# A change to a kernel

A Trainium2 kernel in raw Bass. Each change is traced through the code before it is run; then its result is given, and at the end why.

## The kernel

This version passes the check below. Parts that the changes do not touch are left out, as marked.

~~~python
import concourse.bass as bass
from concourse import mybir
from contextlib import ExitStack
def gnn_two_layers(nc, x, src_t, dst_t, etype_t, weight_t, dst_c, edge_cols,
                   we1, be1, we2, be2, wn1, bn1, wn2, bn2, w_rel, b_rel, out):
    f32, bf16, i32, u32 = mybir.dt.float32, mybir.dt.bfloat16, mybir.dt.int32, mybir.dt.uint32
    ALU, ACT, AX = mybir.AluOpType, mybir.ActivationFunctionType, mybir.AxisListType
    ds = bass.ds
    P = 128
    NPAD, D = x.shape
    TPG = 7
    NG = NPAD // (P * TPG)
    NTILE = NG * TPG
    TC = 4
    CH = TC * P
    NCH = src_t.shape[1] // TC
    NROW = dst_c.shape[0]
    NPAIR = NCH // 2
    SL = 4
    W = 32
    EA = edge_cols.shape[1] // 2
    H1 = we2.shape[0]
    H2 = wn2.shape[0]
    QR = H1 + H2
    R = w_rel.shape[0]
    RANGE_AT = 4
    MAXPASS = (NPAD + W - 1) // W
    TOP = NPAD - W
    KEY = W + 2
    EPS = 1e-5
    SUP = 16
    NSUP = NCH // SUP
    FED_ROWS = P // SUP
    FED_AT = 13
    NQ = (NCH + SL - 1) // SL
    assert NG % 2 == 0 and NCH % 2 == 0 and NCH > 2 * SL and TC * H1 == P and 2 * H2 == P and 2 * EA == P and 3 * W <= P
    assert NQ % 2 == 0 and W == 32
# ... lines 38 to 44 stand in the diff
    ctx = ExitStack()
    with ctx:
        def sb(name, shape, dt=f32):
            return ctx.enter_context(nc.sbuf_tensor(name, shape, dt))
        def sem(name):
            return ctx.enter_context(nc.semaphore(name))
        def slot_sems(name, n=SL):
            return [sem(f"{name}{k}") for k in range(n)]
# ... lines 53 to 56 left out
        zero_col = sb("zero_col", [P, 1])
# ... lines 58 to 70 left out
        iota_key = sb("iota_key", [P, R, W])
        row_i = sb("row_i", [3 * W, 1], i32)
        row_f = sb("row_f", [3 * W, 1])
        dst_f = sb("dst_f", [P, NCH * TC])
        late = sb("late", [P, 2 * NCH * TC])
        et_key = late[:, 0:NCH * TC]
# ... lines 77 to 81 left out
        base_c = sb("base_c", [P, NROW])
        base_i = sb("base_i", [P, NROW], i32)
        range_max = sb("range_max", [1, 1])
        range_i = sb("range_i", [1, 2], i32)
        passes_i = sb("passes_i", [1, 1], i32)
        res = sb("res", [P, NTILE, D])
        agg = sb("agg", [P, NPAD])
# ... lines 89 to 102 stand in the diff
        shared = sb("shared", [P, SL * TC * (EA + H1) + 2 * CH])
        hT = [sb("hT", [P, TPG * P]), shared[:, 0:TPG * P]]
        stats = sb("stats", [P, 2, TPG, 6])
        mv = sb("mv", [P, NTILE, 2])
        std = sb("std", [P, NTILE])
        rstd = sb("rstd", [P, NTILE])
        shift = sb("shift", [P, NTILE])
# ... lines 110 to 114 left out
        ea = [in_shared(TC * EA) for s in range(SL)]
        prow = [in_shared(TC * H1).rearrange("p (t o) -> p t o", o=H1) for s in range(SL)]
        msg1_sb, msg2_sb = (in_shared(CH) for _ in range(2))
# ... lines 118 to 123 stand in the diff
        et_w = [sb(f"et_w{s}", [P, TC, R]) for s in range(SL)]
        w_sums = [sb(f"w_sums{k}", [R, 2, W]) for k in range(2)]
# ... lines 126 to 131 stand in the diff
        h1_sb = sb("h1_sb", [P, P])
        h2_sb = sb("h2_sb", [P, 2 * P])
        tile_sums = sb("tile_sums", [P, D])
        fed_rows = h[2]
        fed_ids = [h[3].rearrange("p j d -> p (j d)")[0:1, k * P:(k + 1) * P].bitcast(i32) for k in range(2)]
        bank = [ctx.enter_context(nc.psum_tensor(f"bank{k}", [P, 512], f32)) for k in range(8)]
# ... lines 138 to 143 stand in the diff
        dstf_landed = sem("dstf_landed")
        range_step = sem("range_step")
        zeroed = sem("zeroed")
        ident_set = sem("ident_set")
        ramps_set = sem("ramps_set")
        fold_step = sem("fold_step")
        range_set = sem("range_set")
        range_stored = sem("range_stored")
        range_back = sem("range_back")
        prep_step, edges_set = sem("prep_step"), sem("edges_set")
        ids_landed, weight_landed = sem("ids_landed"), sem("weight_landed")
        passes_set = sem("passes_set")
# ... lines 156 to 167 stand in the diff
        pass_ready = sem("pass_ready")
        pass_step = sem("pass_step")
        idx_landed, ea_landed = slot_sems("idx_landed", 2), slot_sems("ea_landed")
# ... lines 171 to 176 stand in the diff
        msg2_biased, msg2_done = sem("msg2_biased"), sem("msg2_done")
        tiles_copied, agg_added = sem("tiles_copied"), sem("agg_added")
        idx1_landed, rows_landed = slot_sems("idx1_landed", 2), slot_sems("rows_landed")
        offsets_set, keys_set, hot1_built = sem("offsets_set"), sem("keys_set"), slot_sems("hot1_built")
        scattered, sums_copied = slot_sems("scattered"), slot_sems("sums_copied")
        projected, half_added, pair_added = slot_sems("projected", 2), sem("half_added"), slot_sems("pair_added", 2)
        pass1_ready, pass1_step = sem("pass1_ready"), sem("pass1_step")
        fed_ids_landed, fed_row_landed = sem("fed_ids_landed"), slot_sems("fed_row_landed", 2)
# ... lines 185 to 204 left out
        HALVES = ((0, 4), (4, TPG))
        SLOT_USES = [(NCH - s + SL - 1) // SL for s in range(SL)]
        HALF_USES = [(NPAIR + 1) // 2, NPAIR // 2]
        class Chunk:
            def __init__(self, m, quad, u):
                self.m, self.slot, q = m, u % SL, quad + u // SL
                self.quad = q
                self.i = q * SL + self.slot
                self.turn = m * SLOT_USES[self.slot] + q
                self.n = m * NCH + self.i
# ... lines 215 to 233 left out
        def group(t, g, n=1):
            return t[:, g * TPG:(g + n) * TPG, :]
        def banks_of(k, n):
            return bank[2 * (k % n)], bank[2 * (k % n) + 1]
        def tiles_of(ps, n):
            return ps[:, 0:n * P].rearrange("p (j d) -> p j d", d=P)
# ... lines 240 to 248 left out
        def all_quads(eng, m, step):
            with eng.Fori(0, NQ // 2 - 1) as two:
                for k in range(2):
                    for u in range(SL):
                        step(Chunk(m, two * 2 + k, u), k, m * (NQ // 2) + two)
            for k in range(2):
                for u in range(min(SL, NCH - (NQ - 2 + k) * SL)):
                    step(Chunk(m, NQ - 2 + k, u), k, m * (NQ // 2) + (NQ // 2 - 1))
# ... lines 257 to 264 left out
        def superchunks(eng, m, step):
            with eng.Fori(0, NSUP // 2) as two:
                for half in range(2):
                    for u in range(SUP):
                        quad = (half * SUP + u) // SL
                        step(Chunk(m, two * (2 * SUP // SL) + quad, u % SL), u, quad % 2,
                             m * (NQ // 2) + two * (SUP // SL) + quad // 2, Lone(m, two, half), Lone(m, two + half, 1 - half))
            for u in range(NCH - NSUP * SUP):
                quad = NSUP * SUP // SL + u // SL
                step(Chunk(m, quad, u % SL), u, quad % 2, m * (NQ // 2) + quad // 2, Lone(m, NSUP // 2, 0), None)
        def tiles_gathered(c, u, lone):
            if c.slot != FED_AT % SL:
# ... lines 277 to 294 stand in the diff
        def hold(eng):
            eng.nop(nofuse=True)
        def number_of_passes(eng):
            eng.wait_ge(passes_set, 1)
            return eng.value_load(passes_i[0:1, 0:1], min_val=1, max_val=MAXPASS)
        def window_start(eng, c):
            return eng.value_load(base_i[0:1, ds(c.i, 1)], min_val=0, max_val=TOP)
        def node_rows(t, group, n=1):
            return t[ds(group * (TPG * P), n * TPG * P), :].rearrange("(j p) d -> p j d", p=P)
# ... lines 304 to 310 left out
        def _(sp):
            def load_x(g):
                sp.dma_start(group(res, g), node_rows(x, g)).then_inc(x_landed[g], 16)
            def load_idx(quad, k, landed):
                if isinstance(quad, int) and quad == NQ - 1:
                    n = NCH * TC - quad * SL * TC
                else:
                    n = SL * TC
                sp.dma_start(idx[k][:, 0:n], src_t[:, ds(quad * (SL * TC), n)]).then_inc(landed[k], 16)
            for g in range(2):
                load_x(g)
            for there, source in w_node_parts:
                sp.dma_start(there, source).then_inc(node_consts_landed, 16)
            for g in range(2, 5):
                load_x(g)
            sp.dma_start(dst_rows[:, :, :], dst_c.rearrange("(q k) e -> q k e", q=QP)).then_inc(dst_landed, 16)
# ... lines 327 to 359 stand in the diff
                    sp.dma_start(ea[s][:, :], edge_cols[ds(c.i, 1), :, :].rearrange("c p n -> (c p) n")).then_inc(ea_landed[s], 16)
                    sp.wait_ge(hot_built[s], c.turn + 1)
# ... lines 362 to 388 stand in the diff
            for k in range(HB):
                sp.wait_ge(h_stored[k], 16 * ((NG - k + HB - 1) // HB))
            def load_ids(lone):
                sp.dma_start(fed_ids[lone.half], src_t[:, ds((lone.k * SUP + FED_AT) * TC, 1)].rearrange("p o -> o p"),
                             allow_slow_non_contiguous=True).then_inc(fed_ids_landed, 16)
            def feed(lone, piece):
                _, at = nc.values_load_multi_w_load_instructions(
                    fed_ids[lone.half][0:1, piece * FED_ROWS:(piece + 1) * FED_ROWS], engines=(sp.engine,),
                    min_val=0, max_val=NPAD - 1, skip_runtime_bounds_check_because="a source node's number is below the number of nodes")
                for k, row in enumerate(at):
                    p = piece * FED_ROWS + k
                    sp.dma_start(fed_rows[p:p + 1, lone.half, :], h_tab[ds(row, 1), :]).then_inc(fed_row_landed[lone.half], 16)
            def layer1_pass(m):
                FIRST = FED_AT - SUP + 1
                def step(c, u, k, two, lone, after):
                    if c.slot == 1 and not (after is None and u > NCH - NSUP * SUP - SL):
                        sp.wait_ge(rows_landed[0], 16 * TC * c.turn + 16 * TC)
                        hold(sp)
                        load_idx(c.quad + 1, 1 - k, idx1_landed)
                    if u == 5 and after:
                        load_ids(after)
                    if u - FIRST < SUP:
                        feed(lone, u - FIRST)
                    elif after:
                        if u == FIRST + SUP:
                            sp.wait_ge(fed_ids_landed, 16 * after.ids_turn + 16)
                            hold(sp)
                        feed(after, u - FIRST - SUP)
# ... lines 417 to 435 left out
        def _(pool):
# ... lines 437 to 442 left out
            pool.iota(iota_key_i[:, :, :], [[KEY, R], [1, W]], base=1, channel_multiplier=0).then_inc(ramps_set, 1)
# ... lines 444 to 451 left out
            def gather(c, k, two, table, rows_of, used, idx_there, landed, tiles=range(TC)):
                s = c.slot
                pool.wait_ge(used[s], c.turn + 1)
                hold(pool)
                pool.wait_ge(idx_there[k], 16 * two + 16)
                hold(pool)
                for t in tiles:
                    pool.indirect_dma_start(
# ... lines 460 to 475 stand in the diff
            def step1(c, u, k, two, lone, after):
                gather(c, k, two, h_tab, rows, scattered, idx1_landed, rows_landed, range(u == FED_AT, TC))
            with pool.Fori(0, passes) as m:
# ... lines 479 to 492 stand in the diff
                ins.then_inc(h_done, 1)
            def copy_hT(g):
                wait_if(act, pqr_ready, 2 * (g - 1))
                for a, (t0, t1) in enumerate(HALVES):
# ... lines 497 to 533 stand in the diff
            def copy_tile_sums(c):
                act.wait_ge(tiles_summed, c.n + 1)
                act.activation(tile_sums[:, :], ps_tiles[:, 0:D], ACT.Copy).then_inc(tiles_copied, 1)
            def relu_msg1(c):
                act.wait_ge(msg1_summed, c.n + 1)
                act.activation(msg1_sb[:, :], ps_msg1[:, :], ACT.Relu, bias=be2_col[:, 0:1]).then_inc(msg1_done, 1)
            def relu_msg2(c):
                act.wait_ge(msg2_biased, c.n + 1)
# ... lines 542 to 548 stand in the diff
                    copy_tile_sums(before2)
                if c:
# ... lines 551 to 558 stand in the diff
                act.activation(group(res, g)[:, t0:t1, :], tiles_of(banks_of(g, 3)[1], t1 - t0), ACT.Copy).then_inc(mid_copied, 1)
            act.wait_ge(res_done, NG)
            copy_mid(0)
            for g in range(NG + 1):
                if g + 1 < NG:
                    copy_mid(g + 1)
                if g < NG:
                    std_of(NG + g, g)
# ... lines 567 to 575 stand in the diff
                        act.wait_ge(projected[p.half], p.turn + 1)
                    act.wait_ge(scattered[c.slot], c.turn + 2)
                    act.activation(rel_sums[p.half][:, :, k, :],
                                   bank[c.slot][:, 0:RW].rearrange("p (r n) -> p r n", n=W), ACT.Copy)
                    act.activation(w_sums[p.half][:, k, :], bank[c.slot][0:R, RW:RW + W], ACT.Copy)\
                       .then_inc(sums_copied[c.slot], 1)
            with act.Fori(0, passes) as m:
                with act.Fori(0, NPAIR // 2) as quad:
                    for u in range(2):
                        copy_sums(Pair(m, quad, u))
                for u in range(NPAIR % 2):
# ... lines 587 to 593 stand in the diff
                ins.then_inc(stats_done, 1)
                dve.wait_ge(stats_done, n + 1)
                for j in range(TPG):
                    ins = dve.bn_aggr(mv[:, g * TPG + j, :], stats[:, g % 2, j, :])
                ins.then_inc(aggr_done, 1)
            def scales(n, g):
                there = slice(g * TPG, (g + 1) * TPG)
# ... lines 601 to 612 stand in the diff
                dve.tensor_reduce(most[:, :], dst_rows[:, :, :], AX.X, ALU.max).then_inc(range_set, 1)
                dve.wait_ge(range_set, 2)
                dve.tensor_tensor(most[:, :], most[:, :], least[:, :], ALU.subtract).then_inc(range_set, 1)
            def ramps():
                dve.wait_ge(ramps_set, 5)
                dve.tensor_copy(iota_key[:, :, :], iota_key_i[:, :, :])
                dve.tensor_copy(iota_f[:, :], iota_i[:, :])
                dve.tensor_copy(row_f[:, :], row_i[:, :]).then_inc(prep_step, 1)
# ... lines 621 to 625 left out
            def first_windows():
                dve.tensor_scalar_min(base_c[:, :], base0[:, :], float(TOP)).then_inc(pass_step, 1)
                dve.wait_ge(pass_step, 1)
                dve.tensor_copy(base_i[:, :], base_c[:, :]).then_inc(pass_ready, 1)
            def count_passes():
                dve.wait_ge(range_back, 32)
                dve.tensor_reduce(range_max[:, :], range_row[:, :], AX.X, ALU.max).then_inc(range_step, 1)
                dve.wait_ge(range_step, 1)
                dve.tensor_copy(range_i[:, 0:1], range_max[:, :]).then_inc(range_step, 1)
                dve.wait_ge(range_step, 2)
# ... lines 636 to 668 stand in the diff
                dve.tensor_scalar_min(base_c[:, :], base_f[:, :], float(TOP)).then_inc(step, 1)
                dve.wait_ge(step, steps + 2)
                dve.tensor_copy(base_i[:, :], base_c[:, :]).then_inc(ready, 1)
            def match_window(c):
                return dve.scalar_tensor_tensor(
# ... lines 674 to 690 stand in the diff
                match_window(c)
                dve.wait_ge(dst_wide_landed[s], 16 * c.turn + 16)
                hold(dve)
# ... lines 694 to 699 stand in the diff
            def add_chunk(c):
                start = window_start(dve, c)
                dve.wait_ge(chunk_summed, c.n + 1)
                dve.wait_ge(agg_added, c.n + 1)
                dve.tensor_tensor(agg[:, ds(start, W)], agg[:, ds(start, W)], ps_agg[:, 0:W], ALU.add).then_inc(agg_added, 1)
# ... lines 705 to 715 stand in the diff
                    bias_msg2(before)
# ... lines 717 to 723 stand in the diff
                t0, t1 = HALVES[0]
                there = group(res, g)[:, t0:t1, :]
                dve.wait_ge(agg_transposed, 2 * g + 1)
                dve.tensor_tensor(there, there, tiles_of(banks_of(g, 3)[0], t1 - t0), ALU.add).then_inc(mid_added, 1)
            dve.wait_ge(res_done, NG)
            for g in range(NG + 1):
                if g < NG:
                    add_mid(g)
                    dve.wait_ge(mid_added, g + 1)
                    dve.wait_ge(mid_copied, g + 1)
# ... lines 734 to 739 stand in the diff
            dve.wait_ge(weight_landed, 16)
            dve.wait_ge(edges_set, 2)
            def build_hot1(p):
                k = p.half
                for n, c in enumerate(p.chunks):
                    dve.tensor_scalar(offset[k][:, n * TC:(n + 1) * TC], dst_f[:, ds(c.i * TC, TC)], base_c[:, ds(c.i, 1)],
                                      -1.0, ALU.subtract, ALU.max).then_inc(offsets_set, 1)
                for n, c in enumerate(p.chunks):
                    dve.wait_ge(scattered[c.slot], c.turn + 1)
                    match_window(c)
                    for t in range(TC):
                        at = ds(c.i * TC + t, 1)
# ... lines 752 to 758 left out
                for n, c in enumerate(p.chunks):
# ... lines 760 to 765 left out
                    for t in range(TC):
                        ins = dve.scalar_tensor_tensor(
# ... lines 768 to 770 left out
            def add_pair(p):
                for n, c in enumerate(p.chunks):
# ... lines 773 to 779 left out
                    dve.tensor_tensor(agg[:, ds(start, W)], agg[:, ds(start, W)], bank[4 + p.half][:, n * W:(n + 1) * W],
                                      ALU.add).then_inc(pair_added[p.half] if n else half_added, 1)
# ... lines 782 to 792 left out
            for g in range(NG):
                for a, (t0, t1) in enumerate(HALVES):
                    there = group(res, g)[:, t0:t1, :]
                    dve.wait_ge(agg_transposed, 2 * (NG + g) + a + 1)
                    dve.scalar_tensor_tensor(out=there, in0=tiles_of(banks_of(g, 3)[a], t1 - t0), scalar=0.0, in1=there,
                                             op0=ALU.max, op1=ALU.add).then_inc(fin_done, 1)
        @block.tensor
        def _(pe):
# ... lines 801 to 807 stand in the diff
                        ins = pe.transpose(banks_of(2 * g, 4)[a][:, (j - t0) * P:(j - t0 + 1) * P], h[g % HB][:, j, :], ident[:, :])
                    ins.then_inc(h_transposed, 1)
            def project_nodes(g):
                wait_if(pe, pqr_copied, 2 * (g - 1))
                for a, (t0, t1) in enumerate(HALVES):
                    pe.wait_ge(hT_copied, 2 * g + a + 1)
                    for j in range(t0, t1):
                        ins = pe.matmul(banks_of(2 * g + 1, 4)[a][:, (j - t0) * P:(j - t0 + 1) * P],
                                        hT[g % 2][:, j * P:(j + 1) * P], w_node[:, :], start=True, stop=True)
                    ins.then_inc(pqr_ready, 1)
# ... lines 818 to 823 left out
            pe.wait_ge(pqr_copied, 2 * NG)
            pe.wait_ge(consts_landed, 16 * N_CONST)
            pe.wait_ge(fold_step, TC - 1)
            def sum_h1(c):
                s = c.slot
# ... lines 829 to 835 stand in the diff
                              start=False, stop=False)
                pe.wait_ge(prow_landed[s], 16 * TC * c.turn + 16 * TC)
                pe.matmul(ps_h1[:, 0:P], prow[s][:, :, :].rearrange("p t o -> p (t o)"), ident[:, :], start=False, stop=True)\
                  .then_inc(h1_summed[s], 1)
            def sum_msg1(c):
                pe.wait_ge(h1_done, c.n + 1)
                for t in range(TC):
                    ins = pe.matmul(ps_msg1[:, t * P:(t + 1) * P], w2_tile[:, t, :], h1_sb[:, :], start=True, stop=True)
                ins.then_inc(msg1_summed, 1)
            def sum_h2(c):
                s = c.slot
                pe.wait_ge(msg1_done, c.n + 1)
                for a in range(2):
                    there = ps_h2[a * H2:(a + 1) * H2, 0:2 * P]
                    cols = slice(a * 2 * P, (a + 1) * 2 * P)
                    pe.matmul(there, wn1_msg[:, :], msg1_sb[:, cols], start=True, stop=False)
                    ins = pe.matmul(there, qr_w[s][:, H1:QR], hotT[s % 2][:, cols], start=False, stop=True)
                ins.then_inc(h2_summed[s], 1)
            def sum_msg2(c):
                pe.wait_ge(h2_done, c.n + 1)
                for t in range(TC):
                    a, b = t // 2, t % 2
                    ins = pe.matmul(ps_msg2[:, t * P:(t + 1) * P], h2_sb[:, b * P:(b + 1) * P], wn2_half[:, a, :],
                                    start=True, stop=True)
                ins.then_inc(msg2_summed, 1)
            def sum_tiles(c):
                pe.wait_ge(msg2_done, c.n + 1)
                for t in range(TC):
                    ins = pe.matmul(ps_tiles[t * W:(t + 1) * W, 0:D], hot[c.slot][:, t, :], msg2_sb[:, t * P:(t + 1) * P],
                                    start=True, stop=True)
                ins.then_inc(tiles_summed, 1)
            def sum_chunk(c):
                pe.wait_ge(tiles_copied, c.n + 1)
# ... lines 869 to 875 stand in the diff
                    sum_h1(c)
                if before2:
                    sum_tiles(before2)
                if c:
                    sum_msg1(c)
                if before2:
                    sum_chunk(before2)
                if before:
                    sum_msg2(before)
            with pe.Fori(0, passes) as m:
                pipelined(m, pe, step)
            pe.wait_ge(res_done, NG)
            pe.wait_ge(agg_added, passes * NCH + 1)
            for g in range(NG):
# ... lines 890 to 893 left out
                for j in range(t0, t1):
                    at = (g * TPG + j) * P
                    ins = pe.transpose(first[:, (j - t0) * P:(j - t0 + 1) * P], agg[:, at:at + P], ident[:, :])
# ... lines 897 to 899 left out
                for j in range(t2, t3):
                    at = (g * TPG + j) * P
                    ins = pe.matmul(second[:, (j - t2) * P:(j - t2 + 1) * P], agg[:, at:at + P], ident[:, :],
# ... lines 903 to 934 left out
            PAIRS = SUP // 2
# ... lines 936 to 963 left out
    group, chunk, tiles, block = 2 * 7 * 128, 512, 4, 2 * 512
# ... lines 965 to 997 left out
~~~

## The check

Each version is built for the chip and then run in the instruction-level simulator with its race detector on. The run must end, and the outputs must be finite and agree with the reference within bounds. A version can fail by a data race, a semaphore race, a deadlock, NaN or inf, wrong values, a read of memory that it has not written, or a refusal by the build. The simulator fills memory that was never written with NaN and refuses most reads of bytes that still belong to an earlier tile.

## Change 1, to the kernel above

~~~diff
--- before.py
+++ after.py
@@ -38,7 +38,7 @@
     QP = max(q for q in range(1, P + 1) if NROW % q == 0)
     QC = NROW // QP
     p_tab = nc.dram_tensor("p_tab", [NPAD, H1], f32).ap()
-    qr_tab = nc.dram_tensor("qr_tab", [3, NPAD, QR], bf16).ap()
+    qr_tab = nc.dram_tensor("qr_tab", [NPAD, QR], f32).ap()
     h_tab = nc.dram_tensor("h_tab", [NPAD, D], f32).ap()
     base_d = nc.dram_tensor("base_d", [QP, QC], f32).ap()
     range_d = nc.dram_tensor("range_d", [QP, QC], f32).ap()
@@ -89,14 +89,9 @@
         assert QC * CH + NROW <= 2 * NCH * TC
         dst_rows = late[0:QP, 0:QC * CH].bitcast(i32).rearrange("q (k e) -> q k e", e=CH)
         range_row = late[0:1, QC * CH:QC * CH + NROW]
-        pqr = agg[:, :].rearrange("p (j d) -> p j d", d=P)
-        PT = 2 * TPG
-        NPART = NTILE // PT
-        PART = PT * QR // 2
-        PB = 3
-        assert 3 * PB * PART <= 2 * NCH * TC
-        qr_part = [[late[:, (3 * k + t) * PART:(3 * k + t + 1) * PART].bitcast(bf16).rearrange("p (j d) -> p j d", d=QR)
-                    for t in range(3)] for k in range(PB)]
+        PQ = 4
+        assert QC * CH + NROW + 2 * TPG * P <= 2 * NCH * TC and 2 * TPG * P <= SL * TC * D
+        pqr_late = late[:, QC * CH + NROW:QC * CH + NROW + 2 * TPG * P]
         HB = 4
         h_place = sb("h_place", [P, HB, TPG, D])
         h = [h_place[:, k, :, :] for k in range(HB)]
@@ -118,6 +113,8 @@
         rows_place = sb("rows_place", [P, SL * TC * D])
         dst_wide = [rows_place[0:3 * W, s * CH:(s + 1) * CH].bitcast(i32) for s in range(SL)]
         rows = [rows_place[:, s * TC * D:(s + 1) * TC * D].rearrange("p (t d) -> p t d", d=D) for s in range(SL)]
+        pqr = [t[:, k * TPG * P:(k + 1) * TPG * P].rearrange("p (j d) -> p j d", d=P)
+               for t in (pqr_late, rows_place) for k in range(2)]
         RW = R * W
         hot_rel = [shared[:, k * TC * RW:(k + 1) * TC * RW].rearrange("p (t n) -> p t n", n=RW) for k in range(2)]
         rel_sums = [h[k].rearrange("p j d -> p (j d)")[:, 0:2 * RW].rearrange("p (r c n) -> p r c n", r=R, c=2) for k in range(2)]
@@ -126,6 +123,7 @@
         offset = [sb(f"offset{k}", [P, 2 * TC]) for k in range(2)]
         key = [sb(f"key{k}", [P, 2 * TC]) for k in range(2)]
         idx = [sb(f"idx{k}", [P, SL * TC], i32) for k in range(2)]
+        qr_f = [hT[0][0:3 * W, s * QR:(s + 1) * QR] for s in range(SL)]
         qr_w = [sb(f"qr_w{s}", [3 * W, QR], bf16) for s in range(SL)]
         hot = [sb(f"hot{s}", [P, TC, W]) for s in range(SL)]
         hotT = [sb(f"hotT{s}", [3 * W, CH], bf16) for s in range(2)]
@@ -138,6 +136,7 @@
         ps_h1, ps_msg1, ps_h2, ps_msg2, ps_tiles, ps_agg = bank[0:6]
         ps_iota, ps_row = bank[6][:, 0:W], bank[6][0:3 * W, W:W + 1]
         ps_key = bank[7][:, 0:R * W]
+        ps_split = [bank[6][0:2 * W, 2 * W + s * QR:2 * W + (s + 1) * QR] for s in range(SL)]
         consts_landed = sem("consts_landed")
         node_consts_landed = sem("node_consts_landed")
         dst_landed = sem("dst_landed")
@@ -156,12 +155,11 @@
         x_landed = slot_sems("x_landed", NG)
         stats_done, aggr_done, std_done = sem("stats_done"), sem("aggr_done"), sem("std_done")
         rstd_done, shift_done = sem("rstd_done"), sem("shift_done")
-        h_done, res_done = sem("h_done"), sem("res_done")
+        xn_done, relu_done, res_done = sem("xn_done"), sem("relu_done"), sem("res_done")
+        h_done, h_high_scaled, h_high_done = sem("h_done"), sem("h_high_scaled"), sem("h_high_done")
         h_transposed, hT_copied = sem("h_transposed"), sem("hT_copied")
         pqr_ready, pqr_copied = sem("pqr_ready"), sem("pqr_copied")
-        hi_done, res1_done, mid_done, lo_done = sem("hi_done"), sem("res1_done"), sem("mid_done"), sem("lo_done")
-        p_stored, parts_stored = sem("p_stored"), slot_sems("parts_stored", PB)
-        half_cleared = sem("half_cleared")
+        p_stored, agg_zeroed = slot_sems("p_stored", PQ), sem("agg_zeroed")
         agg_transposed, mid_added, mid_copied = sem("agg_transposed"), sem("mid_added"), sem("mid_copied")
         h_stored, agg_cleared = slot_sems("h_stored", HB), sem("agg_cleared")
         fin_done, out_stored = sem("fin_done"), sem("out_stored")
@@ -171,6 +169,8 @@
         qr_landed, prow_landed = slot_sems("qr_landed"), slot_sems("prow_landed")
         dst_wide_landed = slot_sems("dst_wide_landed")
         h1_summed, h2_summed, hot_built = slot_sems("h1_summed"), slot_sems("h2_summed"), slot_sems("hot_built")
+        split_hi, split_lo = slot_sems("split_hi"), slot_sems("split_lo")
+        split_res, split_mid = sem("split_res"), sem("split_mid")
         msg1_summed, msg2_summed = sem("msg1_summed"), sem("msg2_summed")
         tiles_summed, chunk_summed = sem("tiles_summed"), sem("chunk_summed")
         h1_done, msg1_done, h2_done = sem("h1_done"), sem("msg1_done"), sem("h2_done")
@@ -277,18 +277,30 @@
                 return TC * c.turn + TC
             return (c.m * (TC * SLOT_USES[c.slot] - (NSUP + 1)) + lone.k * (TC * SUP // SL - 1)
                     + (TC * (u // SL + 1) - (u >= FED_AT)))
+        def quads_after_first(eng, m, step):
+            for k in range(2):
+                for u in range(SL):
+                    step(Chunk(m, k, u), k, k > 0)
+            with eng.Fori(1, NQ // 2 - 1) as two:
+                for k in range(2):
+                    for u in range(SL):
+                        step(Chunk(m, two * 2 + k, u), k, True)
+            for k in range(2):
+                for u in range(min(SL, NCH - (NQ - 2 + k) * SL)):
+                    step(Chunk(m, NQ - 2 + k, u), k, True)
         def pipelined(m_, eng, step):
             L = (NCH - 3) // SL
-            at = lambda i, quad=0: Chunk(m_, quad + i // SL, i % SL)
-            step(at(0), None, None, at(1))
-            step(at(1), at(0), None, at(2))
+            assert 2 + SL * L + 2 < NCH
+            at = lambda i, quad=0: Chunk(m_, quad + i // SL, i % SL) if not isinstance(quad, int) or i < NCH else None
+            step(at(0), None, None, at(1), at(2), at(3))
+            step(at(1), at(0), None, at(2), at(3), at(4))
             with eng.Fori(0, L) as quad:
                 for i in range(2, SL + 2):
-                    step(*(at(k, quad) for k in (i, i - 1, i - 2, i + 1)))
+                    step(*(at(k, quad) for k in (i, i - 1, i - 2, i + 1, i + 2, i + 3)))
             for i in range(2 + SL * L, NCH):
-                step(at(i), at(i - 1), at(i - 2), at(i + 1) if i + 1 < NCH else None)
-            step(None, at(NCH - 1), at(NCH - 2), None)
-            step(None, None, at(NCH - 1), None)
+                step(*(at(k) for k in (i, i - 1, i - 2, i + 1, i + 2, i + 3)))
+            step(None, at(NCH - 1), at(NCH - 2), None, None, None)
+            step(None, None, at(NCH - 1), None, None, None)
         def all_free(eng, *semaphores):
             for semaphore in semaphores:
                 eng.nop(nofuse=True).then_inc(semaphore, 1)
@@ -327,33 +339,31 @@
             for g in range(5, NG):
                 load_x(g)
             load_idx(0, 0, idx_landed)
+            load_idx(1, 1, idx_landed)
             sp.wait_ge(zeroed, 5)
             for there, source in edge_consts:
                 sp.dma_start(there, source).then_inc(consts_landed, 16)
             sp.dma_start(dst_f[:, :].bitcast(i32), dst_t).then_inc(dstf_landed, 16)
             for g in range(NG):
                 sp.wait_ge(pqr_copied, 2 * g + 2)
-                sp.dma_start(node_rows(p_tab, g), group(pqr, g)[:, :, 0:H1]).then_inc(p_stored, 16)
-                if g == RANGE_AT:
+                sp.dma_start(node_rows(p_tab, g), pqr[g % PQ][:, :, 0:H1]).then_inc(p_stored[g % PQ], 16)
+                sp.dma_start(node_rows(qr_tab, g), pqr[g % PQ][:, :, H1:P]).then_inc(p_stored[g % PQ], 16)
+                if g == RANGE_AT - 2:
                     sp.wait_ge(range_set, 3)
                     sp.dma_start(base_d, least[:, :]).then_inc(range_stored, 16)
                     sp.dma_start(range_d, most[:, :]).then_inc(range_stored, 16)
-                if g == RANGE_AT + 1:
+                if g == RANGE_AT - 1:
                     sp.wait_ge(range_stored, 32)
                     sp.dma_start(range_row[0:1, :], range_d.rearrange("q k -> (q k)").partition_broadcast(1)).then_inc(range_back, 16)
                     sp.dma_start(base0[:, :], base_d.rearrange("q k -> (q k)").partition_broadcast(P)).then_inc(range_back, 16)
-            for q in range(NPART):
-                sp.wait_ge(lo_done, q + 1)
-                for t in range(3):
-                    sp.dma_start(node_rows(qr_tab[t], q * (PT // TPG), PT // TPG), qr_part[q % PB][t]).then_inc(parts_stored[q % PB], 16)
             passes = number_of_passes(sp)
-            def parts_all_stored(eng):
-                for k in range(PB):
-                    eng.wait_ge(parts_stored[k], 48 * ((NPART - k + PB - 1) // PB))
+            def tables_stored(eng):
+                for k in range(PQ):
+                    eng.wait_ge(p_stored[k], 32 * ((NG - k + PQ - 1) // PQ))
             def layer0_pass(m):
                 sp.wait_ge(pass_ready, m + 1)
                 hold(sp)
-                def step(c, k, two):
+                def step(c, k, later):
                     s = c.slot
                     sp.wait_ge(h1_summed[s], c.turn + 1)
                     hold(sp)
@@ -362,27 +372,31 @@
                     hold(sp)
                     sp.dma_start(dst_wide[s], dst_c[ds(c.i, 1), :].rearrange("c e -> (c e)").partition_broadcast(3 * W))\
                       .then_inc(dst_wide_landed[s], 16)
-                    if s == SL - 1:
+                    if s == SL - 1 and later:
                         load_idx(c.quad + 1, 1 - k, idx_landed)
                     start = window_start(sp, c)
-                    sp.wait_ge(h2_summed[s], c.turn + 1)
+                    sp.wait_ge(split_hi[s], c.turn + 1)
                     hold(sp)
-                    sp.dma_start(qr_w[s][:, :], qr_tab[:, ds(start, W), :]).then_inc(qr_landed[s], 16)
-                all_quads(sp, m, step)
+                    sp.dma_start(qr_f[s][:, :], qr_tab[ds(start, W), :].rearrange("(a w) o -> a w o", a=1).broadcast_to([3, W, QR]))\
+                      .then_inc(qr_landed[s], 16)
+                quads_after_first(sp, m, step)
                 for s in range(SL):
                     sp.wait_ge(h1_summed[s], m * SLOT_USES[s] + SLOT_USES[s] + 1)
                     hold(sp)
                 load_idx(0, 0, idx_landed)
-            parts_all_stored(sp)
+                load_idx(1, 1, idx_landed)
+            tables_stored(sp)
             with sp.Fori(0, passes) as m:
                 layer0_pass(m)
-            sp.wait_ge(idx_landed[0], passes * (16 * NQ // 2) + 16)
-            hold(sp)
+            for k in range(2):
+                sp.wait_ge(idx_landed[k], passes * (16 * NQ // 2) + 16)
+                hold(sp)
             load_idx(0, 0, idx1_landed)
             sp.dma_start(et_key.bitcast(i32), etype_t).then_inc(ids_landed, 16)
             sp.dma_start(w_f, weight_t).then_inc(weight_landed, 16)
             for g in range(NG):
-                sp.wait_ge(h_done, NG + g + 1)
+                sp.wait_ge(h_done, g + 1)
+                sp.wait_ge(h_high_done, g + 1)
                 sp.dma_start(node_rows(h_tab, g), h[g % HB]).then_inc(h_stored[g % HB], 16)
             passes = number_of_passes(sp)
             passes = number_of_passes(sp)
@@ -460,16 +474,31 @@
                         out=rows_of[s][:, t, :], out_offset=None, in_=table,
                         in_offset=bass.IndirectOffsetOnAxis(ap=idx[k][:, s * TC + t:s * TC + t + 1], axis=0),
                     ).then_inc(landed[s], 16)
+            pool.memset(agg[:, 0:NPAD // 2], 0.0).then_inc(agg_zeroed, 1)
             for g in range(NG):
-                pool.wait_ge(h_done, g + 1)
+                pool.wait_ge(xn_done, g + 1)
+                pool.tensor_scalar_max(h[g % HB], h[g % HB], 0.0).then_inc(relu_done, 1)
+                pool.wait_ge(relu_done, g + 1)
                 pool.tensor_tensor(group(res, g), h[g % HB], group(res, g), ALU.add).then_inc(res_done, 1)
-            pool.wait_ge(p_stored, 16 * NG)
+            for k in range(PQ):
+                pool.wait_ge(p_stored[k], 32 * ((NG - k + PQ - 1) // PQ))
             passes = number_of_passes(pool)
             with pool.Fori(0, passes) as m:
                 all_quads(pool, m, lambda c, k, two: gather(c, k, two, p_tab, prow, h1_summed, idx_landed, prow_landed))
+            t0, t1 = HALVES[1]
             for g in range(NG):
                 pool.wait_ge(agg_transposed, 2 * g + 2)
                 pool.memset(agg[:, g * TPG * P:(g + 1) * TPG * P], 0.0).then_inc(agg_cleared, 1)
+                if g >= HB:
+                    pool.wait_ge(h_stored[g % HB], 16 * (g // HB))
+                pool.wait_ge(rstd_done, NG + g + 1)
+                for j in range(t0, t1):
+                    at = g * TPG + j
+                    ins = pool.tensor_scalar(h[g % HB][:, j, :], res[:, at, :], mv[:, at, 0:1], rstd[:, at:at + 1],
+                                             ALU.subtract, ALU.mult)
+                ins.then_inc(h_high_scaled, 1)
+                pool.wait_ge(h_high_scaled, g + 1)
+                pool.tensor_scalar_max(h[g % HB][:, t0:t1, :], h[g % HB][:, t0:t1, :], 0.0).then_inc(h_high_done, 1)
             for k in range(HB):
                 pool.wait_ge(h_stored[k], 16 * ((NG - k + HB - 1) // HB))
             passes = number_of_passes(pool)
@@ -479,14 +508,14 @@
                 superchunks(pool, m, step1)
         @block.scalar
         def _(act):
-            all_free(act, *sums_copied)
+            all_free(act, *sums_copied, *split_hi)
             def std_of(n, g):
                 act.wait_ge(aggr_done, n + 1)
                 act.activation(std[:, g * TPG:(g + 1) * TPG], mv[:, g * TPG:(g + 1) * TPG, 1], ACT.Sqrt, bias=eps_col[:, 0:1])\
                    .then_inc(std_done, 1)
-            def normalise(n, g):
-                act.wait_ge(shift_done, n + 1)
-                for j in range(TPG):
+            def normalise(g):
+                act.wait_ge(shift_done, g + 1)
+                for j in range(*HALVES[0]):
                     at = g * TPG + j
                     ins = act.activation(h[g % HB][:, j, :], res[:, at, :], ACT.Relu, bias=shift[:, at:at + 1],
                                          scale=rstd[:, at:at + 1])
@@ -497,37 +526,35 @@
                     act.wait_ge(h_transposed, 2 * g + a + 1)
                     act.activation(hT[g % 2][:, t0 * P:t1 * P], banks_of(2 * g, 4)[a][:, 0:(t1 - t0) * P], ACT.Copy)\
                        .then_inc(hT_copied, 1)
+            def copy_pqr(g):
+                if g >= PQ:
+                    act.wait_ge(p_stored[g % PQ], 32 * (g // PQ))
+                for a, (t0, t1) in enumerate(HALVES):
+                    act.wait_ge(pqr_ready, 2 * g + a + 1)
+                    act.activation(pqr[g % PQ][:, t0:t1, :], tiles_of(banks_of(2 * g + 1, 4)[a], t1 - t0), ACT.Copy)\
+                       .then_inc(pqr_copied, 1)
             act.wait_ge(zeroed, 5)
-            for g in range(NG + 2):
+            act.activation(agg[:, NPAD // 2:], zero_col[:, :].broadcast_to([P, NPAD // 2]), ACT.Copy).then_inc(agg_zeroed, 1)
+            for g in range(NG + 3):
                 if g < NG:
                     std_of(g, g)
-                if 1 <= g <= NG:
-                    if g - 1 >= HB:
-                        act.wait_ge(h_transposed, 2 * (g - HB))
-                        act.wait_ge(res_done, g - HB)
-                    normalise(g - 1, g - 1)
-                if g >= 2:
+                if 2 <= g <= NG + 1:
                     copy_hT(g - 2)
+                if g >= 3:
+                    copy_pqr(g - 3)
+                if g == NG:
+                    act.wait_ge(dstf_landed, 16)
+                    act.activation(dst_f[:, :], dst_f[:, :].bitcast(i32), ACT.Copy).then_inc(edges_set, 1)
             act.wait_ge(range_set, 3)
             act.wait_ge(passes_set, 1)
-            def hi(q):
-                act.wait_ge(pqr_copied, 2 * (PT // TPG) * (q + 1))
-                if q >= PB:
-                    act.wait_ge(parts_stored[q % PB], 48 * (q // PB))
-                act.activation(qr_part[q % PB][0], pqr[:, q * PT:(q + 1) * PT, H1:P], ACT.Copy).then_inc(hi_done, 1)
-            def mid(q):
-                act.wait_ge(res1_done, q + 1)
-                act.activation(qr_part[q % PB][1], pqr[:, q * PT:(q + 1) * PT, H1:P], ACT.Copy).then_inc(mid_done, 1)
-            hi(0)
-            for q in range(NPART):
-                if q + 1 < NPART:
-                    hi(q + 1)
-                mid(q)
-            act.wait_ge(dstf_landed, 16)
-            act.activation(dst_f[:, :], dst_f[:, :].bitcast(i32), ACT.Copy).then_inc(edges_set, 1)
-            act.wait_ge(p_stored, 16 * NG)
-            act.wait_ge(lo_done, NPART)
-            act.activation(agg[:, NPAD // 2:], zero_col[:, :].broadcast_to([P, NPAD // 2]), ACT.Copy).then_inc(half_cleared, 1)
+            def split_first(c):
+                s = c.slot
+                act.wait_ge(qr_landed[s], 16 * c.turn + 16)
+                act.activation(ps_split[s], qr_f[s][0:2 * W, :], ACT.Copy)
+                act.activation(qr_w[s][:, :], qr_f[s][:, :], ACT.Copy).then_inc(split_hi[s], 1)
+            def split_second(c):
+                act.wait_ge(split_res, c.n + 1)
+                act.activation(qr_w[c.slot][0:2 * W, :], ps_split[c.slot], ACT.Copy).then_inc(split_mid, 1)
             def relu_h2(c):
                 act.wait_ge(h2_summed[c.slot], c.turn + 2)
                 act.activation(h2_sb[:, :], ps_h2[:, 0:2 * P], ACT.Relu, bias=bn1_col[:, 0:1]).then_inc(h2_done, 1)
@@ -542,7 +569,7 @@
                 act.activation(msg2_sb[:, :], msg2_sb[:, :], ACT.Relu).then_inc(msg2_done, 1)
             act.wait_ge(consts_landed, 16 * N_CONST)
             passes = number_of_passes(act)
-            def step(c, before, before2, after):
+            def step(c, before, before2, after, after2, after3):
                 if before:
                     relu_h2(before)
                 if before2:
@@ -551,8 +578,18 @@
                     relu_msg1(c)
                 if before:
                     relu_msg2(before)
+                if after2:
+                    split_second(after2)
+                if after3:
+                    split_first(after3)
             with act.Fori(0, passes) as m:
+                for u in range(3):
+                    split_first(Chunk(m, 0, u))
+                for u in range(2):
+                    split_second(Chunk(m, 0, u))
                 pipelined(m, act, step)
+            act.wait_ge(ids_landed, 16)
+            act.activation(et_key, et_key.bitcast(i32), ACT.Copy, scale=float(KEY), bias=1.0).then_inc(edges_set, 1)
             def copy_mid(g):
                 t0, t1 = HALVES[1]
                 act.wait_ge(agg_transposed, 2 * g + 2)
@@ -567,9 +604,7 @@
                 if g >= 1:
                     if g - 1 >= HB:
                         act.wait_ge(h_stored[(g - 1) % HB], 16 * ((g - 1) // HB))
-                    normalise(NG + g - 1, g - 1)
-            act.wait_ge(ids_landed, 16)
-            act.activation(et_key, et_key.bitcast(i32), ACT.Copy, scale=float(KEY), bias=1.0).then_inc(edges_set, 1)
+                    normalise(g - 1)
             def copy_sums(p):
                 for k, c in enumerate(p.chunks):
                     if k == 0:
@@ -587,7 +622,7 @@
                     copy_sums(Pair(m, NPAIR // 2, u))
         @block.vector
         def _(dve):
-            all_free(dve, *hot_built, *pair_added)
+            all_free(dve, agg_added, *hot_built, *pair_added)
             def statistics(n, g):
                 for j in range(TPG):
                     ins = dve.bn_stats(stats[:, g % 2, j, :], res[:, g * TPG + j, :])
@@ -601,12 +636,19 @@
                 dve.wait_ge(std_done, n + 1)
                 dve.reciprocal(rstd[:, there], std[:, there]).then_inc(rstd_done, 1)
                 dve.wait_ge(rstd_done, n + 1)
+            def shifts(g):
+                there = slice(g * TPG, (g + 1) * TPG)
                 dve.scalar_tensor_tensor(out=shift[:, there], in0=mv[:, there, 0], scalar=-1.0, in1=rstd[:, there],
                                          op0=ALU.mult, op1=ALU.mult).then_inc(shift_done, 1)
-            def copy_pqr(g):
-                for a, (t0, t1) in enumerate(HALVES):
-                    dve.wait_ge(pqr_ready, 2 * g + a + 1)
-                    dve.tensor_copy(group(pqr, g)[:, t0:t1, :], tiles_of(banks_of(2 * g + 1, 4)[a], t1 - t0)).then_inc(pqr_copied, 1)
+            def scale_x(g):
+                if g >= HB:
+                    dve.wait_ge(h_transposed, 2 * (g - HB + 1))
+                    dve.wait_ge(res_done, g - HB + 1)
+                for j in range(TPG):
+                    at = g * TPG + j
+                    ins = dve.tensor_scalar(h[g % HB][:, j, :], res[:, at, :], mv[:, at, 0:1], rstd[:, at:at + 1],
+                                            ALU.subtract, ALU.mult)
+                ins.then_inc(xn_done, 1)
             def least_and_range():
                 dve.wait_ge(dst_landed, 16)
                 dve.tensor_reduce(least[:, :], dst_rows[:, :, :].bitcast(u32), AX.X, ALU.min).then_inc(range_set, 1)
@@ -636,33 +678,20 @@
                 dve.tensor_single_scalar(range_i[:, 1:2], range_i[:, 0:1], 5, ALU.logical_shift_right).then_inc(range_step, 1)
                 dve.wait_ge(range_step, 3)
                 dve.tensor_scalar_add(passes_i[:, :], range_i[:, 1:2], 1).then_inc(passes_set, 1)
-            for g in range(NG + 3):
+            for g in range(NG + 1):
                 if g < NG:
                     dve.wait_ge(x_landed[g], 16)
                     statistics(g, g)
-                if 1 <= g <= NG:
+                if g >= 1:
                     scales(g - 1, g - 1)
-                if g >= 3:
-                    copy_pqr(g - 3)
+                    scale_x(g - 1)
                 if g == 1:
                     ramps()
                 if g == RANGE_AT:
                     least_and_range()
-                if g == RANGE_AT + 5:
+                if g == RANGE_AT + 6:
                     count_passes()
                     first_windows()
-            def remainder(q):
-                dve.wait_ge(hi_done, q + 1)
-                there = pqr[:, q * PT:(q + 1) * PT, H1:P]
-                dve.tensor_tensor(there, there, qr_part[q % PB][0], ALU.subtract).then_inc(res1_done, 1)
-            def low(q):
-                dve.wait_ge(mid_done, q + 1)
-                dve.tensor_tensor(qr_part[q % PB][2], pqr[:, q * PT:(q + 1) * PT, H1:P], qr_part[q % PB][1], ALU.subtract).then_inc(lo_done, 1)
-            remainder(0)
-            for q in range(NPART):
-                if q + 1 < NPART:
-                    remainder(q + 1)
-                low(q)
             def set_windows(m, step, ready, steps):
                 dve.tensor_scalar_add(base_f[:, :], base_f[:, :], float(W)).then_inc(step, 1)
                 dve.wait_ge(step, steps + 1)
@@ -674,17 +703,15 @@
                     out=hot[c.slot][:, :, :], in0=tiled(ps_iota, TC), scalar=base_c[:, ds(c.i, 1)],
                     in1=wide(dst_f[:, ds(c.i * TC, TC)], W), op0=ALU.add, op1=ALU.is_equal)
             dve.wait_ge(prep_step, 1)
+            dve.wait_ge(pqr_copied, 2 * NG)
             dve.tensor_copy(ps_iota, iota_f[:, :])
             dve.tensor_copy(ps_row, row_f[:, :])
             dve.tensor_copy(ps_key, iota_key[:, :, :].rearrange("p r n -> p (r n)")).then_inc(prep_step, 1)
             dve.tensor_copy(base_f[:, :], base0[:, :]).then_inc(pass_step, 1)
-            dve.wait_ge(p_stored, 16 * NG)
-            dve.wait_ge(lo_done, NPART)
-            dve.memset(agg[:, 0:NPAD // 2], 0.0).then_inc(agg_added, 1)
+            dve.wait_ge(agg_zeroed, 2)
             dve.wait_ge(prep_step, 2)
             dve.wait_ge(consts_landed, 16 * N_CONST)
             dve.wait_ge(edges_set, 1)
-            dve.wait_ge(half_cleared, 1)
             passes = number_of_passes(dve)
             def build_hot(c):
                 s = c.slot
@@ -694,6 +721,14 @@
                 dve.scalar_tensor_tensor(out=hotT[s % 2][:, :], in0=dst_wide[s], scalar=base_c[0:3 * W, ds(c.i, 1)],
                                          in1=ps_row.broadcast_to([3 * W, CH]), op0=ALU.subtract, op1=ALU.is_equal)\
                    .then_inc(hot_built[s], 1)
+            def remainder(c):
+                s = c.slot
+                dve.wait_ge(split_hi[s], c.turn + 2)
+                dve.tensor_tensor(ps_split[s], ps_split[s], qr_w[s][0:2 * W, :], ALU.subtract).then_inc(split_res, 1)
+            def last_part(c):
+                s = c.slot
+                dve.wait_ge(split_mid, c.n + 1)
+                dve.tensor_tensor(qr_w[s][0:W, :], ps_split[s][0:W, :], qr_w[s][0:W, :], ALU.subtract).then_inc(split_lo[s], 1)
             def relu_h1(c):
                 dve.wait_ge(h1_summed[c.slot], c.turn + 2)
                 dve.tensor_scalar(h1_sb[:, :], ps_h1[:, 0:P], be1_col[:, 0:1], 0.0, ALU.add, ALU.max).then_inc(h1_done, 1)
@@ -705,11 +740,14 @@
             def bias_msg2(c):
                 dve.wait_ge(msg2_summed, c.n + 1)
                 dve.tensor_tensor(msg2_sb[:, :], ps_msg2[:, :], bn2_rep[:, :], ALU.add).then_inc(msg2_biased, 1)
-            def step(c, before, before2, after):
+            def step(c, before, before2, after, after2, after3):
                 if c:
                     relu_h1(c)
+                if after2:
+                    remainder(after2)
                 if after:
                     build_hot(after)
+                    last_part(after)
                 if before2:
                     add_chunk(before2)
                 if before:
@@ -717,7 +755,10 @@
             with dve.Fori(0, passes) as m:
                 dve.wait_ge(pass_ready, m + 1)
                 hold(dve)
+                for u in range(2):
+                    remainder(Chunk(m, 0, u))
                 build_hot(Chunk(m, 0, 0))
+                last_part(Chunk(m, 0, 0))
                 pipelined(m, dve, step)
                 set_windows(m + 1, pass_step, pass_ready, 2 * m + 2)
             def add_mid(g):
@@ -734,6 +775,7 @@
                     statistics(NG + g, g)
                 if g >= 1:
                     scales(NG + g - 1, g - 1)
+                    shifts(g - 1)
             dve.tensor_scalar_add(base_f[:, :], base0[:, :], -float(W)).then_inc(prep_step, 1)
             dve.wait_ge(prep_step, 3)
             dve.wait_ge(agg_cleared, NG)
@@ -801,7 +843,7 @@
             all_free(pe, *h1_summed, *h2_summed, *scattered, *projected)
             pe.wait_ge(ident_set, 2)
             def transpose_h(g):
-                pe.wait_ge(h_done, g + 1)
+                pe.wait_ge(relu_done, g + 1)
                 wait_if(pe, hT_copied, 2 * (g - 1))
                 for a, (t0, t1) in enumerate(HALVES):
                     for j in range(t0, t1):
@@ -829,7 +871,7 @@
                 pe.wait_ge(ea_landed[s], 16 * c.turn + 16)
                 for q in range(2):
                     pe.matmul(ps_h1[:, 0:P], w1_pair[:, q, :], ea[s][:, q * P:(q + 1) * P], start=(q == 0), stop=False)
-                pe.wait_ge(qr_landed[s], 16 * c.turn + 16)
+                pe.wait_ge(split_lo[s], c.turn + 1)
                 pe.wait_ge(hot_built[s], c.turn + 2)
                 for t in range(TC):
                     pe.matmul(ps_h1[t * H1:(t + 1) * H1, 0:P], qr_w[s][:, 0:H1], hotT[s % 2][:, t * P:(t + 1) * P],
@@ -869,7 +911,7 @@
                 pe.wait_ge(agg_added, c.n + 1)
                 pe.matmul(ps_agg[:, 0:W], tile_sums[:, :], fold_tiles[:, :], start=True, stop=True).then_inc(chunk_summed, 1)
             passes = number_of_passes(pe)
-            def step(c, before, before2, after):
+            def step(c, before, before2, after, after2, after3):
                 if before:
                     sum_h2(before)
                 if c:
~~~

### Trace

1. The hunks in order.
- `qr_tab` becomes fp32 `[NPAD, QR]`.
- `pqr` leaves `agg` for four buffers, two in `late` and two in `rows_place`. `qr_part` goes.
- New `qr_f` lies in `hT[0]`. New `ps_split` lies in bank 6.
- `h_high_*`, `xn_done`, `relu_done`, `p_stored[PQ]`, `agg_zeroed` and `split_*` are added. `hi_done`, `lo_done`, `parts_stored` and `half_cleared` go.
- `quads_after_first` and the six-argument `pipelined` are added.
- SP gets two idx preloads, an earlier range store and a broadcast qr load gated by `split_hi`.
- Pool clears half of `agg`, applies the ReLU and normalises the high tiles. ACT copies pqr, clears the other half and splits. DVE scales x, forms the remainders and loses `copy_pqr`.
- PE waits on `relu_done` and `split_lo`.

2. Places. `QR = H1 + H2` = 32 + 64 = 96. Four `qr_f` slots take columns 0..383 of the 896 in `hT[0]`. `ps_split` takes bank 6 columns 64..447 on partitions 0..63. `ps_iota` holds columns 0..31 and `ps_row` column 32. No bytes overlap, and 448 is below 512. `rows_place` has 2048 columns against the 1792 used.

3. Could `qr_f` or `dst_wide` overwrite live prologue data? SP runs `tables_stored(sp)` first, at 32 per use of each `p_stored[k]`. Those stores follow `pqr_copied`, which follows the projections that read `hT`. This closes it.

4. Prologue buffers. `copy_pqr(4)` waits for `p_stored[0]` at 32, which is both stores of group 0. `scale_x(4)` waits for `h_transposed` 2 and `res_done` 1. Pool's ReLU ends before `relu_done`, and both the PE transpose and the residual add wait for it. Closed by `pool.wait_ge(relu_done, g + 1)`.

5. Can the earlier range store cycle? SP at g = 2 waits for `range_set` 3, which DVE raises in iteration 4. `scale_x(3)` has no slot wait. The broadcast at g = 3 needs `pqr_copied` 8, raised in ACT iteration 6, and DVE waits for it only at iteration 10. The order is acyclic, given that NG is at least 10. The value of NG is not printed.

6. `idx` counts. Quads 0 and 1 are preloaded. Quad 1 slot 3 loads quad 2 into `idx[0]`, and quad 2 slot 3 loads quad 3 into `idx[1]`. Each buffer receives NQ/2 loads a pass, counting the pair at the pass end, plus one at the start. This matches `16 * two + 16` and the final `passes * (16 * NQ // 2) + 16`. The slot-3 load follows the `h1_summed` of the quad that used the buffer. It closes.

7. Pipeline bounds. In the last loop trip quad = L-1 and i = 5, so `after3` is chunk 4L+4. The assert `2 + SL * L + 2 < NCH` covers it. The tail gives None at NCH and above. Each chunk gets one `remainder` (0 and 1 before the pipeline, then `after2`), so `split_res >= c.n + 1` is right. `last_part` starts with chunk 0 and continues with `after`.

8. Values of the split. `split_first` puts hi on 96 partitions of `qr_w`. `remainder` leaves x-hi on 0..63, and `split_second` writes mid there. `last_part` writes lo on 0..31. The result is lo, mid, hi against three copies of `hotT`, whose sum restores x. Each fp32 `ps_split` operand is the only PSUM tensor input, and PSUM is written only in fp32. The operands are legal.

9. Slot reuse of `qr_w`. ACT step c writes chunk c+3 into the slot of c-1. `relu_h2(c-1)` has already waited for `h2_summed`, so PE is finished there. `split_hi` has one free increment, so SP's `turn + 1` means the previous split, and DVE's `turn + 2` means this one. `split_lo` has none, and PE waits for `turn + 1`. Consistent.

10. `agg`. Pool's memset and ACT's copy raise `agg_zeroed` to 2, and DVE waits for 2 before adding. The free increment on `agg_added` replaces the old memset's. In the middle phase, ACT writes tiles 0..3 of `h`, Pool writes 4..6, and SP waits for `h_done` and `h_high_done`. `shift_done` is now counted once per group, and `normalise(g)` waits for g+1. `ids_landed` comes from a DMA that SP issues before the `h_tab` stores, so the moved `et_key` conversion makes no cycle.

11. Bank 6 now has two engines: ACT writes and reads `ps_split`, while DVE reads `ps_iota` and `ps_row` and rewrites `ps_split`. The Trainium skill's PSUM page says that ScalarE and VectorE on one bank and 32-partition quadrant collide, even at disjoint columns. Is every pair ordered?

12. A middle trip, c = 10. ACT reaches `split_second(12)` and `split_first(13)` after `relu_msg2(9)`. That waits for `msg2_biased` of chunk 9, the last DVE instruction of step 10, behind `build_hot(11)` and `last_part(11)`. DVE in step 11 begins its bank 6 work with `remainder(13)`, which waits for `split_hi` of 13, ACT's last split of step 10. `build_hot(12)` follows on DVE's FIFO. The steady state alternates strictly.

13. Before `pipelined`, ACT runs `for u in range(3): split_first(...)`, gated only by `qr_landed[u]`. DVE runs `remainder` of chunks 0 and 1, gated by `split_hi[u]`. Once `split_first(0)` has finished, DVE may execute `dve.tensor_tensor(ps_split[0], ps_split[0], ...)`. ACT may at the same time execute `act.activation(ps_split[1], ...)`. Both use bank 6, partitions 0..63. ACT's next wait is `qr_landed[1]`, raised by a DMA that needs `split_hi[1] >= 1`, the free increment. No wait carries DVE's remainder to ACT before `split_second(0)`. This pair is unordered.

14. More such pairs. After `remainder(1)`, DVE's `build_hot(0)` reads `ps_iota` on all partitions while ACT's `split_second(1)` reads `ps_split[1]`. In step 0 `before` is None, so ACT has no `relu_msg2` wait. `split_second(2)` needs only `split_res` of chunk 2, and then `split_first(3)` runs, while DVE is in `build_hot(1)`. Unordered again, and repeated at the start of each pass.

15. Weighing. Bytes, counts and values all close. The fault met first is the bank 6 overlap at the opening of the first layer-0 pass, `split_first(1)` against `remainder(0)`, and then `build_hot` against the ACT splits. The bytes are disjoint, so the outcome depends on the race detector judging PSUM by bank between ACT and DVE, as the chip does. The forecast is a PSUM bank conflict. If only bytes are compared, the traced lines would pass.

Verdict before the run: it fails with a data race (chance of passing: 42 in 100).

### Result

The version failed with a data race.

~~~text
PsumBankConflict: PSUM bank conflict (core 0): Activation WRITE(bank6) and the earlier DVE WRITE(bank6) both use PSUM bank 6, partitions 0-31, and nothing orders them: the earlier instruction is DVE instruction #325 and engine Activation is only synchronized with DVE instructions through #323.
Prior Instruction I-6407 : DVE TensorCopy out=[dt.float32@bank6_set+32:[[512, 96], [1, 1]]] in=[dt.float32@row_f_set:[[1, 96], [1, 1]]] 
Current Instruction I-5523 : ACT Activation wait:S[qr_landed0]>=R[Activation_tmp_5520] out=[dt.float32@bank6_set+64:[[512, 64], [1, 96]]] in=[dt.float32@hT_set:[[896, 64], [1, 96]], 0, 1, 0] func=ActivationFunctionType.Copy 
~~~

## Trying a fix

The message pairs ACT's write of bank 6 from column 64, the first `act.activation(ps_split[s], ...)` in `split_first`, with DVE #325, `dve.tensor_copy(ps_row, row_f[:, :])`. ACT knows DVE only through #323. The bytes differ, but both touch partitions 0-31. Steps 13 and 14 found the same fault at later pairs, not this setup pair.

The change put `ps_split` beside `ps_iota` and `ps_row` without ordering the two engines. ACT needs `prep_step` 2. At a pass start, the three first splits, two remainders and two second splits must alternate. ACT's step 0 splits must follow `build_hot(1)`. At the tail, `build_hot(NCH-1)` must follow `split_second(NCH-1)`, which no wait ensures either. Waits suit all places better than moving `ps_split`, whose own remainders would still collide.

~~~diff
--- before.py
+++ after.py
@@ -580,10 +580,13 @@
                     relu_msg2(before)
                 if after2:
+                    act.wait_ge(hot_built[after.slot], after.turn + 2)
                     split_second(after2)
                 if after3:
                     split_first(after3)
+            act.wait_ge(prep_step, 2)
             with act.Fori(0, passes) as m:
                 for u in range(3):
                     split_first(Chunk(m, 0, u))
+                act.wait_ge(split_res, m * NCH + 2)
                 for u in range(2):
                     split_second(Chunk(m, 0, u))
@@ -747,6 +750,6 @@
                     remainder(after2)
                 if after:
+                    last_part(after)
                     build_hot(after)
-                    last_part(after)
                 if before2:
                     add_chunk(before2)
@@ -756,8 +759,10 @@
                 dve.wait_ge(pass_ready, m + 1)
                 hold(dve)
+                dve.wait_ge(split_hi[2], Chunk(m, 0, 2).turn + 2)
                 for u in range(2):
                     remainder(Chunk(m, 0, u))
+                dve.wait_ge(split_mid, m * NCH + 2)
+                last_part(Chunk(m, 0, 0))
                 build_hot(Chunk(m, 0, 0))
-                last_part(Chunk(m, 0, 0))
                 pipelined(m, dve, step)
                 set_windows(m + 1, pass_step, pass_ready, 2 * m + 2)
~~~

Every bank 6 handover between ACT and DVE now has a wait, in setup, pass start, steady steps and tail. The cost is a risk of deadlock, but DVE's step c needs only splits that ACT made by step c-1, and ACT then waits for `hot_built` of c+1, counted with its free increment. The new waits take no bytes. A fault elsewhere in this large change, hidden until now, is the main remaining risk. Chance of passing: 77 in 100.

The patched version passed the check.

The run confirms that the added waits and the swap of `last_part` and `build_hot` together satisfy the check; it tested no hunk alone, and the patched version was not run on a chip. The patch cures the fault: `prep_step` orders the setup copies, and the other waits, with the swap of `last_part` and `build_hot`, make the engines take turns at pass start and tail. It gives up the overlap of the first splits with the first remainders. Another place to mend is `ps_split`'s bank, though turns among the splits stay necessary.

## Why change 1 failed

The rule, in the message and the PSUM page alike, is that two engines on one bank and partition quadrant need an order, even at disjoint columns. Before the change ACT did not touch bank 6 in the layer-0 passes, so DVE needed no order against it there.

The change opened a path to ACT that misses the setup copies. DVE raises `pass_ready` in `first_windows()` and only later fills `ps_iota` and `ps_row`. SP's first qr load waits for `pass_ready`, `tables_stored(sp)` and the free increments of its slot, that of `split_hi` among them; none of these follows those copies. ACT's `split_first` then waits only for `qr_landed[s]`, and no printed ACT wait of the failing version names `prep_step`.

By the PSUM page a real overlap on a chip raises `PSUM_COLLISION` and mostly drops the colliding writes. The reported pair may be kept apart in time by the table stores and the qr load. `build_hot` against the splits has no such delay (not run).

The trace in hindsight. It reached the right kind of fault through another pair. Step 11 found the shared bank and the rule; steps 13 and 14 found pairs that are truly unordered.

Step 15 is false: "The fault met first is the bank 6 overlap at the opening of the first layer-0 pass, `split_first(1)` against `remainder(0)`". The first is `split_first(0)` against the setup copy into `ps_row`, which no step set against ACT.

The result settles step 15's doubt: PSUM is judged by bank and partitions, since columns 32 and 64 to 159 are disjoint. Step 12 looked at a middle trip and no step looked at bank 6 in the tail, where `build_hot(NCH-1)` had no wait on `split_second(NCH-1)`. The patched version orders the setup copies, the pairs of steps 13 and 14, and this tail pair.

To carry over. When a change gives a second engine part of a PSUM bank, check its first access against every other engine's earlier setup access, read or write, to that bank in the same 32-partition quadrants, and the loop's first and last steps as well as its steady state. A ready semaphore raised before those setup accesses does not cover them.
